# A change to a kernel

A Trainium2 kernel in raw Bass. Each change is traced through the code before it is run; then its result is given, and at the end why.

## The inputs

From the reference program:

~~~python
kernel_name = 'mk_seq_preln_d1_jaxref_r8_8eafc3'
~~~

The reference program's inputs, by name, type and shape:

~~~text
L0_attn_x: float32 [8, 512, 128]
L0_attn_in_proj_w: float32 [256, 128]
L0_attn_conv_w: float32 [128, 8]
L0_attn_conv_b: float32 [128]
L0_attn_x_proj_w: float32 [40, 128]
L0_attn_dt_proj_w: float32 [128, 8]
L0_attn_dt_proj_b: float32 [128]
L0_attn_A_log: float32 [128, 16]
L0_attn_D_param: float32 [128]
L0_attn_out_proj_w: float32 [128, 128]
L0_attn_ln1_g: float32 [128]
L0_attn_ln1_b: float32 [128]
L0_attn_ln2_g: float32 [128]
L0_attn_ln2_b: float32 [128]
L0_attn_w1: float32 [512, 128]
L0_attn_b1: float32 [512]
L0_attn_w2: float32 [128, 512]
L0_attn_b2: float32 [128]
L0_ffn_router_w: float32 [128, 8]
L0_ffn_w1: float32 [8, 128, 256]
L0_ffn_w2: float32 [8, 256, 128]
~~~

## The kernel

This version passes the check below. Parts that the changes do not touch are left out, as marked.

~~~python
import concourse.bass as bass
from concourse import mybir
from contextlib import ExitStack
FP32 = mybir.dt.float32
FP32R = mybir.dt.float32r
BF16 = mybir.dt.bfloat16
ALU = mybir.AluOpType
ACT = mybir.ActivationFunctionType
AX = mybir.AxisListType
NB, T, D = 8, 512, 128
P = 128
NT = T // P
NS = 16
KC = 8
HF = 4
NE, FE = 8, 2
PAIRS = NE // 2
WARM = 20
EPS_LN, EPS_TOP = 1e-5, 1e-9
EPS_PAIR = EPS_LN * EPS_LN / (1.0 + EPS_LN)
PAIR_GAIN = (1.0 + EPS_LN) ** -0.5
BCP = 96
V_CONVB, V_DTB, V_D, V_G1, V_B1, V_G2, V_B2, V_FB, V_ALOG = 0, 1, 2, 3, 4, 5, 6, 7, 11
NV = V_ALOG + NS
R_H, R_B = 4, 3
UNITS = [(b, 0, T) for b in range(NB - 1)] + [(NB - 1, 0, T // 2), (NB - 1, T // 2, T // 2)]
NU = len(UNITS)
FIRST_ROUND, ROUNDS = -2, NU + 3
LEAD = FIRST_ROUND + 1
def length(b):
    return UNITS[b][2]
def blocks(b):
    return UNITS[b][2] // P
def goes_on(b):
    return b < NU and UNITS[b][1] > 0
NORMS, FRONT, SCAN, MIDDLE, EXPERT, TAIL = range(6)
def stages(i):
    out = []
    for b in (i + 2, i + 1, i, i - 1, i - 2, i - 3):
        if not 0 <= b < NU:
            b = None
        out.append(b)
    return out
def rounds(body):
    for i in range(FIRST_ROUND, ROUNDS):
        body(i)
def mamba_moe(nc, x, vecs, in_wT, conv_rows, xbc_wT, xdt_w, dt_wT, out_wT, w1T, w2T, b2, router_w,
              moe_w1, moe_w2, identity, select, tie_limit, out):
    ctx = ExitStack()
    with ctx:
        def sb(name, shape, dt=FP32):
            return ctx.enter_context(nc.sbuf_tensor(name, shape, dt))
        def sem(name):
            return ctx.enter_context(nc.semaphore(name))
# ... lines 55 to 81 left out
        delta = sb("delta", [P, 2 * T])
        u = sb("u", [P, 2 * T])
        bc = sb("bc", [BCP, 2 * T], BF16)
# ... lines 85 to 108 left out
        x3T = [sb(f"x3T{k}", [P, T], FP32R) for k in range(2)]
# ... lines 110 to 124 left out
        def bank(name):
            return ctx.enter_context(nc.psum_tensor(name, [P, T], FP32))
        pBC = [bank(f"pBC{k}") for k in range(3)]
        pG = [bank("pG0"), bank("pG1")]
# ... lines 129 to 141 left out
        t1_mm, xnfull_done, xnhi_done, xnlo_done, conv_mm, xc_done = (
            sem("t1_mm"), sem("xnfull_done"), sem("xnhi_done"), sem("xnlo_done"), sem("conv_mm"), sem("xc_done"))
        convf_done, zw_split = sem("convf_done"), sem("zw_split")
        halohi_done, halolo_done = sem("halohi_done"), sem("halolo_done")
        z_mm, zs_done, bc_mm, bchi_done = sem("z_mm"), sem("zs_done"), sem("bc_mm"), sem("bchi_done")
        resid_done, midp_done, bc_done = sem("resid_done"), sem("midp_done"), sem("bc_done")
        delta_mm, delta_read, expd_done, lnd_done = sem("delta_mm"), sem("delta_read"), sem("expd_done"), sem("lnd_done")
        onepd_done, limit_done, g_done, glim_done, relu_e_done, delta_done, u_done = (
            sem("onepd_done"), sem("limit_done"), sem("g_done"), sem("glim_done"), sem("relu_e_done"),
            sem("delta_done"), sem("u_done"))
# ... lines 152 to 154 left out
        yg_done, out_mm, x1_done, xb_done, xx_done = sem("yg_done"), sem("out_mm"), sem("x1_done"), sem("xb_done"), sem("xx_done")
        t2_mm, x2T_done, hid_mm, hid_done, ffn_mm, res_done = (
            sem("t2_mm"), sem("x2T_done"), sem("hid_mm"), sem("hid_done"), sem("ffn_mm"), sem("res_done"))
        t3_mm, x3hi_done, x3T_done = sem("t3_mm"), sem("x3hi_done"), sem("x3T_done")
        m1w_split, rw_split = sem("m1w_split"), sem("rw_split")
        router_mm, rlog_done, rexp_done, rchain, cw_done = (
            sem("router_mm"), sem("rlog_done"), sem("rexp_done"), sem("rchain"), sem("cw_done"))
        ehid_mm, silu_done, eout_mm, ym_done, acc_done = (
            sem("ehid_mm"), sem("silu_done"), sem("eout_mm"), sem("ym_done"), sem("acc_done"))
# ... lines 164 to 167 left out
        crows = nc.dram_tensor("crows", (2, NS, T), FP32, kind="Internal").ap()
        def of(t, b):
            at = b % (t.shape[1] // T) * T
            return t[:, at:at + length(b)]
        def xu(b):
            at = UNITS[b][0] * T + UNITS[b][1]
            return xs[:, at:at + length(b)]
        def wide(t, b):
            return t[:, 0:length(b)]
        def weights(b):
            at = b % NB * NT * NE
            return cw[:, at:at + blocks(b) * NE]
        def tok(ap, j):
            return ap[:, j * D:(j + 1) * D]
        def B_bank(b, n):
            return pBC[(b * NS + n) % R_B]
        def state_at(st, m):
            return (st[SCAN], m) if m < NS else (st[FRONT], m - NS)
        def slot_in(st, busy, idle):
            return busy if st[SCAN] is not None else idle
        FRONT_LOADS = 9
        BACK_LOADS = 5
# ... lines 190 to 194 left out
        def _(sp):
            sp.dma_start(xs4[:, 0], xv[:, 0]).then_inc(x0_loaded, 16)
            sp.dma_start(vec[:, :], vecs).then_inc(w_loaded, 16)
            sp.dma_start(ident[:, :], identity).then_inc(w_loaded, 16)
            sp.dma_start(inw[:, :], in_wT).then_inc(w_loaded, 16)
            sp.dma_start(convb, conv_rows.unsqueeze(0).broadcast_to([P, KC, D])).then_inc(w_loaded, 16)
            sp.dma_start(xbcw[:, :], xbc_wT).then_inc(w_loaded, 16)
            sp.dma_start(xdtw[:, :], xdt_w).then_inc(w_loaded, 16)
            sp.dma_start(dtw[:, :], dt_wT).then_inc(w_loaded, 16)
            sp.dma_start(sel[:, :], select).then_inc(w_loaded, 16)
            sp.dma_start(tie[:, :], tie_limit).then_inc(w_loaded, 16)
            sp.dma_start(xs4[:, 1], xv[:, 1]).then_inc(x1_loaded, 16)
            sp.dma_start(rw[:, :], router_w).then_inc(wm_loaded, 16)
            sp.dma_start(m1w, moe_w1).then_inc(wm_loaded, 16)
            sp.dma_start(xs4[:, 2:NB], xv[:, 2:NB]).then_inc(xr_loaded, 16)
            sp.dma_start(outw[:, :], out_wT).then_inc(wb_loaded, 16)
            sp.dma_start(f1w[:, :], w1T).then_inc(wb_loaded, 16)
            sp.dma_start(f2w[:, :, :], w2T).then_inc(wb_loaded, 16)
            sp.dma_start(b2all[:, :], b2.broadcast_to([P, D])).then_inc(wb_loaded, 16)
            sp.dma_start(m2w[:, :, :, :], moe_w2).then_inc(wb_loaded, 16)
            for i in range(-1, ROUNDS):
                b = i + 1
                if b < NU:
                    sp.wait_ge(crow_done, b + 1)
                    if b >= 2:
                        sp.wait_ge(C_loaded[3], 16 * (b - 1))
                    sp.dma_start(crows[b % 2][:, 0:length(b)], crow[NS:2 * NS, 0:length(b)]).then_inc(crow_stored, 16)
                    sp.wait_ge(crow_stored, 16 * (b + 1))
                    for q in range(4):
                        if b >= 1 and q < 2:
                            sp.wait_ge(quad_added[q], 16 * b)
                        elif b >= 1:
                            sp.wait_ge(ysum_done, 2 * (b - 1) + q - 1)
                        sp.dma_start(hC[:, 4 * q:4 * q + 4, 0:length(b)],
                                     crows[b % 2:b % 2 + 1, 4 * q:4 * q + 4, 0:length(b)].broadcast_to([P, 4, length(b)])).then_inc(C_loaded[q], 16)
                b = i - 3
                if 0 <= b < NU:
                    sp.wait_ge(acc_done, (b + 1) * PAIRS)
                    batch, j = UNITS[b][0], UNITS[b][1] // P
                    sp.dma_start(ov[:, batch, j:j + blocks(b)], xs4[:, batch, j:j + blocks(b)]).then_inc(stored, 16)
            sp.wait_ge(stored, 16 * NU)
        HIDDEN_AT = [2, 4, 6, 8, 10, 12, 14, 16]
        SILU_AT = [3, 5, 7, 9, 11, 13, 15, 17]
        OUT_AT = [5, 7, 9, 11, 13, 15, 17, 19]
        ACT_WEIGHS = (0, 2, 4, 6)
        WEIGH_AT = [6, 8, 10, 12, 14, 16, 18, 20]
        CONV_AT = (14, 14, 14, 15, 15, 16, 16, 16)
        CONV_TERMS = ((0, 0), (1, 0), (0, 1))
        FFN_AT = (12, 12, 13, 13)
        BANK = dict(t1=0, conv=0, bc=0, delta=0, z=0, h3=1, t3=1, router=1, out=1, t2=1, h0=1, h1=1, h2=1, ffn=1)
        def z_bank(st):
            return slot_in(st, BANK["z"], 1 - BANK["z"])
        def ln_place(st, b):
            return wide(slot_in(st, pG[BANK["bc"]], lnd), b)
        def experts_at(slots, n, st):
            for e, slot in enumerate(slots):
                if slot < NS and slot == n and st[EXPERT] is not None:
                    yield st[EXPERT], e
                if slot >= NS and slot - NS == n and st[TAIL] is not None:
                    yield st[TAIL], e
        @block.tensor
        def _(pe):
            turns = [("t3", (1,), EXPERT, 1, x3T_done, 1, 1), ("out", (2,), MIDDLE, 1, x1_done, 1, 1),
                     ("delta", (3,), FRONT, 0, delta_read, 1, 1), ("router", (4,), EXPERT, 1, rlog_done, 1, 1),
                     ("z", (5,), FRONT, 0, zs_done, 1, 1), ("t2", (6,), MIDDLE, 1, x2T_done, 1, 1),
                     ("bc", (7,), FRONT, 0, glim_done, 1, 1), ("h0", (7,), MIDDLE, 1, hid_done, HF, 1),
                     ("h1", (8,), MIDDLE, 1, hid_done, HF, 2), ("h2", (9,), MIDDLE, 1, hid_done, HF, 3),
                     ("h3", (10,), MIDDLE, 1, hid_done, HF, 4), ("ffn", FFN_AT, MIDDLE, 1, res_done, 1, 1),
                     ("t1", (12,), NORMS, 0, xnfull_done, 1, 1), ("conv", CONV_AT, NORMS, 0, xc_done, 1, 1)]
            assert [(t[0], t[3]) for t in turns if t[3] != BANK[t[0]]] == []
            def bank_of(st, k):
                return z_bank(st) if turns[k][0] == "z" else turns[k][3]
            def wait_bank(i, k):
                for back in range(1, 2 * len(turns)):
                    j = k - back
                    r = i if j >= 0 else i - 1
                    if r < FIRST_ROUND:
                        return
                    _, _, stage, _, read, per, nth = turns[j % len(turns)]
                    b = stages(r)[stage]
                    if bank_of(stages(r), j % len(turns)) == bank_of(stages(i), k) and b is not None:
                        if read is glim_done and stages(r)[SCAN] is None:
                            read = resid_done
                        pe.wait_ge(read, b * per + nth)
                        return
            def transposes(b, dst, src, done):
                for j in range(blocks(b)):
                    last = nc.tensor.transpose(tok(dst, j), tok(src, j), ident[:, :])
                last.then_inc(done, 1)
            pe.wait_ge(w_loaded, 16 * FRONT_LOADS)
            nc.tensor.matmul(pG[0][:, 0:D], xdtw[:, :], dtw[:, :], start=True, stop=True).then_inc(deltaw_mm, 1)
            pe.wait_ge(deltaw_done, 1)
            def product(st, name, b, part):
                pg = pG[z_bank(st) if name == "z" else BANK[name]]
                if name == "router":
                    pe.wait_ge(x3T_done, b + 1)
                    if b == 0:
                        pe.wait_ge(rw_split, 2)
                    for j in range(blocks(b)):
                        for k, (a, w) in enumerate(((0, 0), (0, 1), (1, 0))):
                            last = nc.tensor.matmul(pg[:, j * NE:(j + 1) * NE], x3T[a][:, j * P:(j + 1) * P],
                                                    rwp[w][:, :], start=(k == 0), stop=(k == 2))
                    last.then_inc(router_mm, 1)
                elif name == "out":
# ... lines 299 to 301 left out
                    last.then_inc(out_mm, 1)
                elif name == "t1":
                    pe.wait_ge(norm_done[1], b + 1)
                    transposes(b, pg, xn1, t1_mm)
# ... lines 306 to 332 left out
                elif name == "delta":
                    pe.wait_ge(xc_done, b + 1)
                    nc.tensor.matmul(wide(pg, b), deltaw[:, :], of(xc, b), start=True, stop=True).then_inc(delta_mm, 1)
                elif name == "ffn":
                    if part >= blocks(b):
                        return
                    if part == 0:
                        pe.wait_ge(hid_done, HF * b + HF)
                    for k in range(HF):
                        last = nc.tensor.matmul(tok(pg, part), hid[:, k, part * P:(part + 1) * P], f2w[:, k, :],
# ... lines 343 to 345 left out
                else:
                    k = int(name[1])
                    if k == 0:
                        pe.wait_ge(x2T_done, b + 1)
                    nc.tensor.matmul(wide(pg, b), f1w[:, k * P:(k + 1) * P], wide(x2T, b), start=True, stop=True).then_inc(hid_mm, 1)
            def broadcast(row, bank, b, done):
                nc.tensor.matmul(wide(bank, b), sel[:, row:row + 1].broadcast_to([BCP, P]), of(bc, b), start=True, stop=True).then_inc(done, 1)
            def broadcast_B(b, n):
                if n == 0:
                    pe.wait_ge(bc_done, 2 * b + 2)
                if b * NS + n >= R_B:
                    pe.wait_ge(scan_done, b * NS + n - R_B + 1)
                broadcast(n, B_bank(b, n), b, B_mm)
            def expert_hidden(b, e):
                if e == 0:
                    pe.wait_ge(x3T_done, b + 1)
                    if b == 0:
                        pe.wait_ge(m1w_split, 2)
                for f in range(FE):
                    if b * NE + e >= 1:
                        pe.wait_ge(silu_done, b * NE * FE + e * FE + f - 1)
                    for k, (w, a) in enumerate(((0, 0), (1, 0), (0, 1))):
                        last = nc.tensor.matmul(wide(pH[f], b), m1wp[w][:, e, f * P:(f + 1) * P], wide(x3T[a], b),
                                                start=(k == 0), stop=(k == 2))
                    last.then_inc(ehid_mm, 1)
            def expert_out(b, e):
                pe.wait_ge(silu_done, b * NE * FE + e * FE + 2)
                if b * NE + e >= 1:
                    pe.wait_ge(ym_done, b * NE + e)
                for j in range(blocks(b)):
                    for f in range(FE):
                        last = nc.tensor.matmul(tok(pO, j), hm[:, (e % 2) * FE + f, j * P:(j + 1) * P], m2w[:, e, f, :],
                                                start=(f == 0), stop=(f == FE - 1))
                last.then_inc(eout_mm, 1)
            def experts(st, n):
                for b, e in experts_at(HIDDEN_AT, n, st):
                    expert_hidden(b, e)
                for b, e in experts_at(OUT_AT, n, st):
                    expert_out(b, e)
            def broadcasts_at(i, n):
                if i == LEAD:
                    return {13: (NS, NS + 1, NS + 2), 15: (NS + 3,)}.get(n, ())
                return () if i == LEAD + 1 and n < 2 else (n + 2,)
# ... lines 389 to 413 left out
        def _(act):
            act.wait_ge(w_loaded, 16 * FRONT_LOADS)
            act.wait_ge(deltaw_mm, 1)
            nc.scalar.activation(deltaw[:, :], pG[0][:, 0:D], ACT.Copy).then_inc(deltaw_done, 1)
            DECAYS_AFTER = {13: (16, 17, 18)}
            def decays_before(i):
                if i == NU - 2:
                    return {3: (10, 11, 12, 13, 14, 15), 14: (19, 20, 21), 15: (22, 23)}
                if i == NU - 1:
                    return {4: (8, 9, 10), 5: (11, 12), 10: (13, 14, 15)}
                if i == LEAD:
                    return {11: (16, 17), 13: (18,), 14: (19, 20, 21, 22, 23), 15: (24, 25)}
                return {3: (10, 11, 12, 13, 14, 15), 14: (19, 20, 21, 22, 23), 15: (24, 25)}
            def decay(b, n):
                if n == 0:
                    act.wait_ge(delta_done, b + 1)
                    if b == 0:
                        act.wait_ge(negA_done, 1)
                if b >= 1:
                    act.wait_ge(scan_done, (b - 1) * NS + n + 1)
                nc.scalar.activation(dA[:, n, 0:length(b)], of(delta, b), ACT.Exp,
                                     scale=negA[:, n:n + 1]).then_inc(dA_done, 1)
            def normalise(k, b, dst, src):
                h, q = (0, k) if k < 2 else (k, 0)
                act.wait_ge(shift_done[h], b + 1)
                for j in range(blocks(b)):
                    last = nc.scalar.activation(tok(dst, j), tok(src, j), ACT.Identity,
                                                scale=rstd[h][:, q, j:j + 1], bias=shift[h][:, q, j:j + 1])
                last.then_inc(norm_done[k], 1)
            def weigh(b, e):
                act.wait_ge(eout_mm, b * NE + e + 1)
                if e == 0:
                    act.wait_ge(cw_done, b + 1)
                if b * NE + e >= 1:
                    act.wait_ge(ym_done, b * NE + e)
                w = weights(b)
                for j in range(blocks(b)):
                    last = nc.scalar.activation(tok(ym[:, 0, :], j), tok(pO, j), ACT.Copy,
                                                scale=w[:, j * NE + e:j * NE + e + 1])
                last.then_inc(ym_done, 1)
            def gate(st, front):
                act.wait_ge(z_mm, front + 1)
                if front >= 2:
                    act.wait_ge(yg_done, front - 1)
                nc.scalar.activation(of(zs, front), wide(pG[z_bank(st)], front), ACT.Silu).then_inc(zs_done, 1)
            def weigh_even(st, n):
                for b, e in experts_at(WEIGH_AT, n, st):
                    if e in ACT_WEIGHS:
                        weigh(b, e)
            def normalise_input(norms):
                if norms >= 1:
                    act.wait_ge(xnhi_done, norms)
                    act.wait_ge(xnlo_done, norms)
                normalise(1, norms, xn1, xu(norms))
            def decays_and_silu(i, st, n):
# ... lines 469 to 473 left out
                for b, e in experts_at(SILU_AT, n, st):
                    for f in range(FE):
                        act.wait_ge(ehid_mm, b * NE * FE + e * FE + f + 1)
                        if b * NE + e >= 2:
                            act.wait_ge(eout_mm, b * NE + e - 1)
                        nc.scalar.activation(hm[:, (e % 2) * FE + f, 0:length(b)], wide(pH[f], b), ACT.Silu).then_inc(silu_done, 1)
                if n == 3:
                    for m in decays_before(i).get(n, ()):
# ... lines 482 to 484 left out
            def body(i):
                st = stages(i)
                norms, front, middle, expert = st[NORMS], st[FRONT], st[MIDDLE], st[EXPERT]
                for n in range(NS):
                    if norms is not None and n == (8 if i == LEAD else 11) and st[SCAN] is None:
# ... lines 490 to 492 left out
                    if norms is not None and n == (15 if i == LEAD else 11):
                        if norms >= 4:
                            act.wait_ge(x1_done, norms - 3)
                        normalise(0, norms, of(xa, norms), xu(norms))
                    if norms is not None and n == 12:
                        act.wait_ge(t1_mm, norms + 1)
                        if norms == 0:
                            act.wait_ge(gain1_done, 1)
                        nc.scalar.activation(wide(xn1, norms), wide(pG[BANK["t1"]], norms), ACT.Identity,
                                             scale=gain1[:, 0:1], bias=vec[:, V_B1:V_B1 + 1]).then_inc(xnfull_done, 1)
                        if norms == 0:
                            act.wait_ge(consts_set, 1)
                        else:
                            act.wait_ge(z_mm, norms)
                            act.wait_ge(conv_mm, norms)
                        act.wait_ge(xnfull_done, norms + 1)
                        if goes_on(norms):
                            at = length(norms - 1)
                            nc.scalar.activation(xnT[0][:, 0:KC - 1], xnT[0][:, at:at + KC - 1].bitcast(FP32), ACT.Copy).then_inc(halohi_done, 1)
                            act.wait_ge(halohi_done, sum(goes_on(k) for k in range(norms + 1)))
                        nc.scalar.activation(xnT[0][:, KC - 1:KC - 1 + length(norms)], wide(xn1, norms), ACT.Copy).then_inc(xnhi_done, 1)
                    if expert is not None and n == 1:
                        act.wait_ge(t3_mm, expert + 1)
                        if expert >= 1:
                            act.wait_ge(ehid_mm, expert * NE * FE)
                        nc.scalar.activation(wide(x3T[0], expert), wide(pG[BANK["t3"]], expert), ACT.Copy).then_inc(x3hi_done, 1)
                    if front is not None and n == 2:
                        act.wait_ge(conv_mm, front + 1)
                        if front >= 2:
                            act.wait_ge(ysum_done, 2 * front - 3)
                            act.wait_ge(u_done, front - 1)
                            act.wait_ge(delta_mm, front - 1)
                            act.wait_ge(bc_mm, front - 1)
                        nc.scalar.activation(of(xc, front), wide(pG[BANK["conv"]], front), ACT.Silu,
                                             bias=vec[:, V_CONVB:V_CONVB + 1]).then_inc(xc_done, 1)
                        if i == LEAD:
                            nc.scalar.activation(expA[:, :], vec[:, V_ALOG:V_ALOG + NS], ACT.Exp).then_inc(expA_done, 1)
                    if front is not None and n == 6 and i != LEAD:
                        gate(st, front)
                    if front is not None and n == 7:
                        act.wait_ge(bc_mm, front + 1)
                        if front >= 1:
                            act.wait_ge(crow_stored, 16 * front)
                        nc.scalar.activation(wide(crow, front), pG[BANK["bc"]][0:2 * NS, 0:length(front)], ACT.Copy).then_inc(crow_done, 1)
                        nc.scalar.activation(of(bc, front), pG[BANK["bc"]][0:BCP, 0:length(front)], ACT.Copy).then_inc(bchi_done, 1)
                    if n == 3:
                        decays_and_silu(i, st, n)
                    if front is not None and n == 3:
                        bias = vec[:, V_DTB:V_DTB + 1]
                        act.wait_ge(delta_mm, front + 1)
                        nc.scalar.activation(wide(expd, front), wide(pG[BANK["delta"]], front), ACT.Abs, bias=bias)
                        nc.scalar.activation(wide(reld, front), wide(pG[BANK["delta"]], front), ACT.Relu, bias=bias).then_inc(delta_read, 1)
                    if middle is not None and n == 6:
                        act.wait_ge(t2_mm, middle + 1)
                        nc.scalar.activation(wide(x2T, middle), wide(pG[BANK["t2"]], middle), ACT.Identity, scale=vec[:, V_G2:V_G2 + 1],
                                             bias=vec[:, V_B2:V_B2 + 1]).then_inc(x2T_done, 1)
                    if front is not None and n == 4:
                        act.wait_ge(delta_read, front + 1)
                        nc.scalar.activation(wide(expd, front), wide(expd, front), ACT.Exp, scale=-1.0).then_inc(expd_done, 1)
                    if front is not None and n == slot_in(st, 8, 4):
                        act.wait_ge(expd_done, front + 1)
                        if st[SCAN] is not None:
                            act.wait_ge(resid_done, front + 1)
                        nc.scalar.activation(ln_place(st, front), wide(expd, front), ACT.Ln, bias=1.0).then_inc(lnd_done, 1)
                        if front >= 2:
                            act.wait_ge(u_done, front - 1)
                        nc.scalar.activation(of(delta, front), wide(expd, front), ACT.Copy, bias=1.0).then_inc(onepd_done, 1)
                    if expert is not None and n == 5:
                        act.wait_ge(rlog_done, expert + 1)
                        nc.scalar.activation(rexp[:, 0:blocks(expert), :], rlog[:, 0:blocks(expert), :], ACT.Exp).then_inc(rexp_done, 1)
                    if middle is not None and n == 5:
                        if middle >= 1:
                            act.wait_ge(t3_mm, middle)
                        normalise(2, middle, xn2, x1)
                    if n != 3:
                        decays_and_silu(i, st, n)
                    if n != 14:
                        weigh_even(st, n)
                    if norms is not None and n == 10 and st[SCAN] is not None:
                        normalise_input(norms)
                    if middle is not None and 7 <= n < 7 + HF:
                        k = n - 7
                        act.wait_ge(hid_mm, middle * HF + k + 1)
                        if middle == 0:
                            act.wait_ge(m1w_split, 2)
                        nc.scalar.activation(hid[:, k, 0:length(middle)], wide(pG[BANK[f"h{k}"]], middle), ACT.Relu,
                                             bias=vec[:, V_FB + k:V_FB + k + 1]).then_inc(hid_done, 1)
                    if front is not None and n == 9:
                        act.wait_ge(resid_done, front + 1)
                        nc.scalar.activation(wide(midp, front)[64:96, :], wide(resid, front)[64:96, :], ACT.Copy).then_inc(midp_done, 1)
                        nc.scalar.activation(of(bc, front)[32:64, :], wide(resid, front)[32:64, :], ACT.Copy).then_inc(bc_done, 1)
                    for m in DECAYS_AFTER.get(n, ()) if i != LEAD else ():
                        b, m = state_at(st, m)
                        if b is not None:
                            decay(b, m)
                    if i == LEAD and n == 15:
                        gate(st, front)
                    if middle is not None and n == 15:
                        act.wait_ge(t2_mm, middle + 1)
                        normalise(3, middle, xn2, xu(middle))
            rounds(body)
        @block.vector
        def _(dve):
            for part in xnT:
                nc.vector.memset(part[:, 0:KC - 1].bitcast(FP32), 0.0)
            nc.vector.memset(neghalf[:, :, :], -0.5).then_inc(consts_set, 1)
            def split(parts, whole, done):
                nc.vector.tensor_copy(parts[0], whole).then_inc(done, 1)
                dve.wait_ge(done, 1)
                nc.vector.tensor_tensor(parts[1], whole, parts[0].bitcast(FP32), ALU.subtract).then_inc(done, 1)
            def statistics(k, b, src):
                for j in range(blocks(b)):
                    last = nc.vector.bn_stats(stat[k][:, j, :], tok(src, j))
                last.then_inc(stats_done[k], 1)
            def gather(k, b):
                dve.wait_ge(stats_done[k], b + 1)
                if b >= 1:
                    dve.wait_ge(shift_done[k], b)
                for j in range(blocks(b)):
                    last = nc.vector.bn_aggr(mv[k][:, j, :], stat[k][:, j, :])
                last.then_inc(mv_done[k], 1)
            def drive(b, n):
                if n == 0:
                    dve.wait_ge(u_done, b + 1)
                dve.wait_ge(B_mm, b * NS + n + 1)
                nc.vector.tensor_tensor(wide(B_bank(b, n), b), of(u, b), wide(B_bank(b, n), b), ALU.mult).then_inc(dBx_done, 1)
            def sum_pairs(b, q):
                a = 4 * q
                dve.wait_ge(hC_done, b * NS + 4 * q + 4)
                if q == 2:
                    dve.wait_ge(quad_added[1], 16 * (b + 1))
                nc.vector.tensor_tensor(hC[:, a:a + 2, 0:length(b)], hC[:, a:a + 2, 0:length(b)], hC[:, a + 2:a + 4, 0:length(b)], ALU.add).then_inc(quad_done, 1)
            def sum_quad(b, q):
                a = 4 * q
                dve.wait_ge(quad_done, 2 * b + q - 1)
                nc.vector.tensor_tensor(hC[:, a, 0:length(b)], hC[:, a, 0:length(b)], hC[:, a + 1, 0:length(b)], ALU.add).then_inc(quarter_done, 1)
            def sum_total(b, q):
                dve.wait_ge(quarter_done, 2 * b + q - 1)
                if q == 2:
                    if b >= 1:
                        dve.wait_ge(out_mm, b)
                    nc.vector.scalar_tensor_tensor(out=wide(ysum, b), in0=of(xc, b), scalar=vec[:, V_D:V_D + 1],
                                                   in1=hC[:, 4 * q, 0:length(b)], op0=ALU.mult, op1=ALU.add).then_inc(ysum_done, 1)
                else:
                    dve.wait_ge(ysum_done, 2 * b + q - 2)
                    nc.vector.tensor_tensor(wide(ysum, b), wide(ysum, b), hC[:, 4 * q, 0:length(b)],
                                            ALU.add).then_inc(ysum_done, 1)
            def router_head(b):
                dve.wait_ge(router_mm, b + 1)
                nt = blocks(b)
                logits = pG[BANK["router"]][:, 0:nt * NE].rearrange("p (j e) -> p j e", j=nt)
                nc.vector.tensor_reduce(rmax[:, 0:nt], logits, AX.X, ALU.max).then_inc(rchain, 1)
                dve.wait_ge(rchain, R_CHAIN * b + 1)
                nc.vector.tensor_tensor(rlog[:, 0:nt, :], logits, rmax[:, 0:nt].unsqueeze(2).broadcast_to([P, nt, NE]),
                                        ALU.subtract).then_inc(rlog_done, 1)
            def router_tail(b):
                count = [1]
                nt = blocks(b)
                def link(op):
                    count[0] += 1
                    op.then_inc(rchain, 1)
                    dve.wait_ge(rchain, R_CHAIN * b + count[0])
                def over_experts(t):
                    return t[:, 0:nt].unsqueeze(2).broadcast_to([P, nt, NE])
                dve.wait_ge(rexp_done, b + 1)
                link(nc.vector.tensor_tensor(pdif[:, 0:nt, :, :], rexp[:, 0:nt, :].unsqueeze(2).broadcast_to([P, nt, NE, NE]),
                                             rexp[:, 0:nt, :].unsqueeze(3).broadcast_to([P, nt, NE, NE]), ALU.subtract))
                before = pdif[:, 0:nt, :, :].rearrange("p t e j -> p t (e j)")
                link(nc.vector.tensor_tensor(before, before,
                                             tie[:, :].unsqueeze(1).broadcast_to([P, nt, NE * NE]), ALU.is_ge))
                nc.vector.tensor_reduce(rsum[:, 0:nt], rexp[:, 0:nt, :], AX.X, ALU.add)
                link(nc.vector.tensor_reduce(rank[:, 0:nt, :], pdif[:, 0:nt, :, :],
                                             AX.X, ALU.add))
                link(nc.vector.scalar_tensor_tensor(out=topp[:, 0:nt, :], in0=rank[:, 0:nt, :], scalar=2.0, in1=rexp[:, 0:nt, :],
                                                    op0=ALU.is_lt, op1=ALU.mult))
                link(nc.vector.tensor_reduce(tsum[:, 0:nt], topp[:, 0:nt, :], AX.X, ALU.add))
                link(nc.vector.scalar_tensor_tensor(out=tsafe[:, 0:nt], in0=rsum[:, 0:nt], scalar=EPS_TOP, in1=tsum[:, 0:nt],
                                                    op0=ALU.mult, op1=ALU.max))
                link(nc.vector.reciprocal(tinv[:, 0:nt], tsafe[:, 0:nt]))
                assert count[0] == R_CHAIN
                nc.vector.tensor_tensor(weights(b).rearrange("p (j e) -> p j e", j=nt), topp[:, 0:nt, :],
                                        over_experts(tinv), ALU.mult).then_inc(cw_done, 1)
            def weigh(b, e):
                dve.wait_ge(eout_mm, b * NE + e + 1)
                dve.wait_ge(ym_done, b * NE + e)
                if b * PAIRS + e // 2 >= 1:
                    dve.wait_ge(acc_done, b * PAIRS + e // 2)
                w = weights(b)
                for j in range(blocks(b)):
                    last = nc.vector.scalar_tensor_tensor(out=tok(ym[:, 1, :], j), in0=tok(pO, j), scalar=w[:, j * NE + e:j * NE + e + 1],
                                                          in1=tok(ym[:, 0, :], j), op0=ALU.mult, op1=ALU.add)
                last.then_inc(ym_done, 1)
            def body(i):
                st = stages(i)
                norms, front, scan, middle, expert = st[:TAIL]
                for n in range(NS):
                    b, m = state_at(st, n + 1)
                    if b is not None:
                        drive(b, m)
                    if middle is not None and n == 3:
                        dve.wait_ge(x1_done, middle + 1)
                        statistics(2, middle, wide(x1, middle))
                    if n == 0 and middle is not None:
                        sum_pairs(middle, 2)
                    if norms is not None and n == 4:
                        gather(0, norms)
                    if middle is not None and n == 15:
                        gather(3, middle)
                    if scan is not None:
                        dve.wait_ge(dBx_done, scan * NS + n + 1)
                        dve.wait_ge(dA_done, scan * NS + n + 1)
                        if NS * scan + n >= R_H:
                            dve.wait_ge(hC_done, scan * NS + n - R_H + 1)
                        if goes_on(scan):
                            dve.wait_ge(hC_done, (scan - 1) * NS + n + 1)
                        nc.vector.tensor_tensor_scan(hs[:, n % R_H, 0:length(scan)], dA[:, n, 0:length(scan)],
                                                     wide(B_bank(scan, n), scan),
                                                     carry[:, n:n + 1] if goes_on(scan) else 0.0,
                                                     ALU.mult, ALU.add).then_inc(scan_done, 1)
                    if middle is not None and n == 3:
                        gather(2, middle)
                    if n == 5 and expert is not None:
                        router_tail(expert)
                    if n == 8 and front is not None:
                        dve.wait_ge(crow_done, front + 1)
                        dve.wait_ge(bchi_done, front + 1)
                        nc.vector.tensor_tensor(wide(resid, front), pG[BANK["bc"]][0:BCP, 0:length(front)], of(bc, front),
                                                ALU.subtract).then_inc(resid_done, 1)
                    for b, e in experts_at(WEIGH_AT, n, st):
                        if e not in ACT_WEIGHS:
                            weigh(b, e)
                    if n == 0 and middle is not None:
                        sum_quad(middle, 2)
                        sum_total(middle, 2)
                        sum_pairs(middle, 3)
                        sum_quad(middle, 3)
                        sum_total(middle, 3)
                    if n == 1 and expert is not None:
                        dve.wait_ge(x3hi_done, expert + 1)
                        nc.vector.tensor_tensor(wide(x3T[1], expert), wide(pG[BANK["t3"]], expert), wide(x3T[0], expert).bitcast(FP32),
                                                ALU.subtract).then_inc(x3T_done, 1)
                    if n == 2 and middle is not None:
                        dve.wait_ge(out_mm, middle + 1)
                        if middle >= 1:
                            dve.wait_ge(xx_done, middle)
                            dve.wait_ge(norm_done[2], middle)
                        nc.vector.tensor_tensor(wide(x1, middle), of(xa, middle), wide(pG[BANK["out"]], middle), ALU.add).then_inc(x1_done, 1)
                    if n == 4:
                        if expert is not None:
                            router_head(expert)
                    if n == 11 and front is not None:
                        dve.wait_ge(midp_done, front + 1)
                        nc.vector.tensor_tensor(of(bc, front)[64:96, :], wide(resid, front)[64:96, :], wide(midp, front)[64:96, :],
                                                ALU.subtract).then_inc(bc_done, 1)
                    if n == slot_in(st, 9, 5) and front is not None:
                        dve.wait_ge(onepd_done, front + 1)
                        dve.wait_ge(lnd_done, front + 1)
                        g = ln_place(st, front)
                        nc.vector.scalar_tensor_tensor(out=g, in0=of(delta, front), scalar=-1.0, in1=g,
                                                       op0=ALU.add, op1=ALU.subtract).then_inc(g_done, 1)
                        dve.wait_ge(g_done, front + 1)
                        dve.wait_ge(limit_done, front + 1)
                        nc.vector.scalar_tensor_tensor(out=wide(lnd, front), in0=g, scalar=0.0, in1=of(u, front),
                                                       op0=ALU.max, op1=ALU.min).then_inc(glim_done, 1)
                    if n == 3 and norms is not None:
                        if i == FIRST_ROUND:
# ... lines 759 to 772 left out
                        dve.wait_ge(w_loaded, 16 * FRONT_LOADS)
                        nc.vector.tensor_scalar(gain1[:, :], vec[:, V_G1:V_G1 + 1], PAIR_GAIN, None,
                                                ALU.mult).then_inc(gain1_done, 1)
                        dve.wait_ge(convf_done, 1)
                        split([w[:, :, :] for w in convw], convf, convw_done)
                        split([w[:, :] for w in zw], inw[:, D:2 * D], zw_split)
                    if n == 14 and middle is not None:
                        dve.wait_ge(ffn_mm, middle + 1)
                        dve.wait_ge(xx_done, middle + 1)
                        nc.vector.tensor_tensor(xu(middle), xu(middle), wide(pG[BANK["ffn"]], middle), ALU.add).then_inc(res_done, 1)
                        dve.wait_ge(res_done, middle + 1)
                        statistics(3, middle, xu(middle))
            rounds(body)
        @block.gpsimd
        def _(pool):
            pool.wait_ge(consts_set, 1)
            def invert(k, b):
                pool.wait_ge(mv_done[k], b + 1)
                if b >= 1:
                    pool.wait_ge(norm_done[k], b)
                    if k == 0:
                        pool.wait_ge(norm_done[1], b)
                nt = blocks(b)
                eps = (EPS_LN, EPS_PAIR) if k == 0 else (EPS_LN,)
                for q, e in enumerate(eps):
                    nc.gpsimd.tensor_scalar(vare[k][:, q, 0:nt], mv[k][:, 0:nt, 1], e, 1.0, ALU.add, ALU.mult)
                nc.gpsimd.tensor_scalar(vare[k][:, len(eps), 0:nt], mv[k][:, 0:nt, 0], -1.0, 0.0, ALU.mult, ALU.add).then_inc(vare_done[k], 1)
                pool.wait_ge(vare_done[k], b + 1)
                nc.gpsimd.tensor_tensor(rstd[k][:, :, 0:nt], vare[k][:, 0:len(eps), 0:nt], neghalf[:, 0:len(eps), 0:nt], ALU.pow).then_inc(rstd_done[k], 1)
                pool.wait_ge(rstd_done[k], b + 1)
                nc.gpsimd.tensor_tensor(shift[k][:, :, 0:nt], rstd[k][:, :, 0:nt],
                                        vare[k][:, len(eps), 0:nt].unsqueeze(1).broadcast_to([P, len(eps), nt]),
                                        ALU.mult).then_inc(shift_done[k], 1)
            def add_pair(b, e):
                pool.wait_ge(ym_done, b * NE + e + 1)
                if b * PAIRS + e // 2 >= 1:
                    pool.wait_ge(acc_done, b * PAIRS + e // 2)
                nc.gpsimd.tensor_tensor(xu(b), xu(b), ym[:, 1, 0:length(b)], ALU.add).then_inc(acc_done, 1)
            def body(i):
                st = stages(i)
                norms, front, scan, middle = st[NORMS], st[FRONT], st[SCAN], st[MIDDLE]
                for n in range(NS):
                    if scan is not None and n in (8, 12):
# ... lines 816 to 855 left out
                    if n == slot_in(st, 10, 5) and front is not None:
                        pool.wait_ge(glim_done, front + 1)
                        pool.wait_ge(relu_e_done, front + 1)
                        nc.gpsimd.tensor_tensor(of(delta, front), wide(reld, front), wide(lnd, front), ALU.subtract).then_inc(delta_done, 1)
                        pool.wait_ge(delta_done, front + 1)
                        nc.gpsimd.tensor_tensor(of(u, front), of(delta, front), of(xc, front), ALU.mult).then_inc(u_done, 1)
                    if n == 15 and middle is not None:
                        invert(3, middle)
                    for b, e in experts_at(WEIGH_AT, n, st):
                        if e % 2 == 1:
                            add_pair(b, e)
                    if n == 12 and norms is not None:
                        pool.wait_ge(xnhi_done, norms + 1)
# ... lines 869 to 876 left out
R_CHAIN = 8
def kernel(**inputs):
# ... lines 879 to 884 left out
    columns = [g("conv_b"), g("dt_proj_b"), g("D_param"), g("ln1_g"), g("ln1_b"), g("ln2_g"), g("ln2_b")]
    columns += list(g("b1").reshape(HF, P))
    xp = g("x_proj_w")
    arrays = dict(
# ... lines 889 to 896 left out
        w1T=g("w1").T,
        w2T=g("w2").T.reshape(HF, P, D).transpose(1, 0, 2),
        b2=g("b2").reshape(1, D),
        router_w=a["L0_ffn_router_w"],
# ... lines 901 to 909 left out
    args = [nc.dram_tensor(f"in_{k}", v.shape, mybir.dt.from_np(v.dtype), kind="ExternalInput").ap()
            for k, v in arrays.items()]
    out = nc.dram_tensor("out_0", (NB, T, D), FP32, kind="ExternalOutput").ap()
# ... lines 913 to 916 left out
~~~

## The check

Each version is built for the chip and then run in the instruction-level simulator with its race detector on. The run must end, and the outputs must be finite and agree with the reference within bounds. A version can fail by a data race, a semaphore race, a deadlock, NaN or inf, wrong values, a read of memory that it has not written, or a refusal by the build. The simulator fills memory that was never written with NaN and refuses most reads of bytes that still belong to an earlier tile.

## Change 1, to the kernel above

~~~diff
--- before.py
+++ after.py
@@ -233,14 +233,14 @@
                     batch, j = UNITS[b][0], UNITS[b][1] // P
                     sp.dma_start(ov[:, batch, j:j + blocks(b)], xs4[:, batch, j:j + blocks(b)]).then_inc(stored, 16)
             sp.wait_ge(stored, 16 * NU)
-        HIDDEN_AT = [2, 4, 6, 8, 10, 12, 14, 16]
-        SILU_AT = [3, 5, 7, 9, 11, 13, 15, 17]
-        OUT_AT = [5, 7, 9, 11, 13, 15, 17, 19]
+        HIDDEN_AT = [0, 2, 4, 6, 8, 10, 12, 14]
+        SILU_AT = [1, 3, 5, 7, 9, 11, 13, 15]
+        OUT_AT = [3, 5, 7, 9, 11, 13, 15, 17]
         ACT_WEIGHS = (0, 2, 4, 6)
-        WEIGH_AT = [6, 8, 10, 12, 14, 16, 18, 20]
+        WEIGH_AT = [4, 6, 8, 10, 12, 14, 16, 18]
         CONV_AT = (14, 14, 14, 15, 15, 16, 16, 16)
         CONV_TERMS = ((0, 0), (1, 0), (0, 1))
-        FFN_AT = (12, 12, 13, 13)
+        FFN_AT = (10, 10, 11, 11)
         BANK = dict(t1=0, conv=0, bc=0, delta=0, z=0, h3=1, t3=1, router=1, out=1, t2=1, h0=1, h1=1, h2=1, ffn=1)
         def z_bank(st):
             return slot_in(st, BANK["z"], 1 - BANK["z"])
@@ -254,13 +254,14 @@
                     yield st[TAIL], e
         @block.tensor
         def _(pe):
-            turns = [("t3", (1,), EXPERT, 1, x3T_done, 1, 1), ("out", (2,), MIDDLE, 1, x1_done, 1, 1),
-                     ("delta", (3,), FRONT, 0, delta_read, 1, 1), ("router", (4,), EXPERT, 1, rlog_done, 1, 1),
-                     ("z", (5,), FRONT, 0, zs_done, 1, 1), ("t2", (6,), MIDDLE, 1, x2T_done, 1, 1),
-                     ("bc", (7,), FRONT, 0, glim_done, 1, 1), ("h0", (7,), MIDDLE, 1, hid_done, HF, 1),
-                     ("h1", (8,), MIDDLE, 1, hid_done, HF, 2), ("h2", (9,), MIDDLE, 1, hid_done, HF, 3),
-                     ("h3", (10,), MIDDLE, 1, hid_done, HF, 4), ("ffn", FFN_AT, MIDDLE, 1, res_done, 1, 1),
-                     ("t1", (12,), NORMS, 0, xnfull_done, 1, 1), ("conv", CONV_AT, NORMS, 0, xc_done, 1, 1)]
+            turns = [("router", (1,), EXPERT, 1, rlog_done, 1, 1), ("out", (2,), MIDDLE, 1, x1_done, 1, 1),
+                     ("delta", (3,), FRONT, 0, delta_read, 1, 1), ("z", (5,), FRONT, 0, zs_done, 1, 1),
+                     ("t2", (5,), MIDDLE, 1, x2T_done, 1, 1), ("h0", (6,), MIDDLE, 1, hid_done, HF, 1),
+                     ("bc", (7,), FRONT, 0, glim_done, 1, 1),
+                     ("h1", (7,), MIDDLE, 1, hid_done, HF, 2), ("h2", (8,), MIDDLE, 1, hid_done, HF, 3),
+                     ("h3", (9,), MIDDLE, 1, hid_done, HF, 4), ("ffn", FFN_AT, MIDDLE, 1, res_done, 1, 1),
+                     ("t1", (12,), NORMS, 0, xnfull_done, 1, 1), ("t3", (14,), MIDDLE, 1, x3T_done, 1, 1),
+                     ("conv", CONV_AT, NORMS, 0, xc_done, 1, 1)]
             assert [(t[0], t[3]) for t in turns if t[3] != BANK[t[0]]] == []
             def bank_of(st, k):
                 return z_bank(st) if turns[k][0] == "z" else turns[k][3]
@@ -511,11 +512,6 @@
                             nc.scalar.activation(xnT[0][:, 0:KC - 1], xnT[0][:, at:at + KC - 1].bitcast(FP32), ACT.Copy).then_inc(halohi_done, 1)
                             act.wait_ge(halohi_done, sum(goes_on(k) for k in range(norms + 1)))
                         nc.scalar.activation(xnT[0][:, KC - 1:KC - 1 + length(norms)], wide(xn1, norms), ACT.Copy).then_inc(xnhi_done, 1)
-                    if expert is not None and n == 1:
-                        act.wait_ge(t3_mm, expert + 1)
-                        if expert >= 1:
-                            act.wait_ge(ehid_mm, expert * NE * FE)
-                        nc.scalar.activation(wide(x3T[0], expert), wide(pG[BANK["t3"]], expert), ACT.Copy).then_inc(x3hi_done, 1)
                     if front is not None and n == 2:
                         act.wait_ge(conv_mm, front + 1)
                         if front >= 2:
@@ -542,7 +538,7 @@
                         act.wait_ge(delta_mm, front + 1)
                         nc.scalar.activation(wide(expd, front), wide(pG[BANK["delta"]], front), ACT.Abs, bias=bias)
                         nc.scalar.activation(wide(reld, front), wide(pG[BANK["delta"]], front), ACT.Relu, bias=bias).then_inc(delta_read, 1)
-                    if middle is not None and n == 6:
+                    if middle is not None and n == 5:
                         act.wait_ge(t2_mm, middle + 1)
                         nc.scalar.activation(wide(x2T, middle), wide(pG[BANK["t2"]], middle), ACT.Identity, scale=vec[:, V_G2:V_G2 + 1],
                                              bias=vec[:, V_B2:V_B2 + 1]).then_inc(x2T_done, 1)
@@ -557,10 +553,10 @@
                         if front >= 2:
                             act.wait_ge(u_done, front - 1)
                         nc.scalar.activation(of(delta, front), wide(expd, front), ACT.Copy, bias=1.0).then_inc(onepd_done, 1)
-                    if expert is not None and n == 5:
+                    if expert is not None and n == 3:
                         act.wait_ge(rlog_done, expert + 1)
                         nc.scalar.activation(rexp[:, 0:blocks(expert), :], rlog[:, 0:blocks(expert), :], ACT.Exp).then_inc(rexp_done, 1)
-                    if middle is not None and n == 5:
+                    if middle is not None and n == 4:
                         if middle >= 1:
                             act.wait_ge(t3_mm, middle)
                         normalise(2, middle, xn2, x1)
@@ -570,8 +566,8 @@
                         weigh_even(st, n)
                     if norms is not None and n == 10 and st[SCAN] is not None:
                         normalise_input(norms)
-                    if middle is not None and 7 <= n < 7 + HF:
-                        k = n - 7
+                    if middle is not None and 6 <= n < 6 + HF:
+                        k = n - 6
                         act.wait_ge(hid_mm, middle * HF + k + 1)
                         if middle == 0:
                             act.wait_ge(m1w_split, 2)
@@ -587,9 +583,14 @@
                             decay(b, m)
                     if i == LEAD and n == 15:
                         gate(st, front)
-                    if middle is not None and n == 15:
+                    if middle is not None and n == 13:
                         act.wait_ge(t2_mm, middle + 1)
                         normalise(3, middle, xn2, xu(middle))
+                    if middle is not None and n == 15:
+                        act.wait_ge(t3_mm, middle + 1)
+                        if middle >= 1:
+                            act.wait_ge(ehid_mm, middle * NE * FE)
+                        nc.scalar.activation(wide(x3T[0], middle), wide(pG[BANK["t3"]], middle), ACT.Copy).then_inc(x3hi_done, 1)
             rounds(body)
         @block.vector
         def _(dve):
@@ -696,7 +697,7 @@
                         sum_pairs(middle, 2)
                     if norms is not None and n == 4:
                         gather(0, norms)
-                    if middle is not None and n == 15:
+                    if middle is not None and n == 13:
                         gather(3, middle)
                     if scan is not None:
                         dve.wait_ge(dBx_done, scan * NS + n + 1)
@@ -711,7 +712,7 @@
                                                      ALU.mult, ALU.add).then_inc(scan_done, 1)
                     if middle is not None and n == 3:
                         gather(2, middle)
-                    if n == 5 and expert is not None:
+                    if n == 4 and expert is not None:
                         router_tail(expert)
                     if n == 8 and front is not None:
                         dve.wait_ge(crow_done, front + 1)
@@ -727,19 +728,18 @@
                         sum_pairs(middle, 3)
                         sum_quad(middle, 3)
                         sum_total(middle, 3)
-                    if n == 1 and expert is not None:
+                    if n == 0 and expert is not None:
                         dve.wait_ge(x3hi_done, expert + 1)
                         nc.vector.tensor_tensor(wide(x3T[1], expert), wide(pG[BANK["t3"]], expert), wide(x3T[0], expert).bitcast(FP32),
                                                 ALU.subtract).then_inc(x3T_done, 1)
+                    if n == 2 and expert is not None:
+                        router_head(expert)
                     if n == 2 and middle is not None:
                         dve.wait_ge(out_mm, middle + 1)
                         if middle >= 1:
                             dve.wait_ge(xx_done, middle)
                             dve.wait_ge(norm_done[2], middle)
                         nc.vector.tensor_tensor(wide(x1, middle), of(xa, middle), wide(pG[BANK["out"]], middle), ALU.add).then_inc(x1_done, 1)
-                    if n == 4:
-                        if expert is not None:
-                            router_head(expert)
                     if n == 11 and front is not None:
                         dve.wait_ge(midp_done, front + 1)
                         nc.vector.tensor_tensor(of(bc, front)[64:96, :], wide(resid, front)[64:96, :], wide(midp, front)[64:96, :],
@@ -776,7 +776,7 @@
                         dve.wait_ge(convf_done, 1)
                         split([w[:, :, :] for w in convw], convf, convw_done)
                         split([w[:, :] for w in zw], inw[:, D:2 * D], zw_split)
-                    if n == 14 and middle is not None:
+                    if n == 12 and middle is not None:
                         dve.wait_ge(ffn_mm, middle + 1)
                         dve.wait_ge(xx_done, middle + 1)
                         nc.vector.tensor_tensor(xu(middle), xu(middle), wide(pG[BANK["ffn"]], middle), ALU.add).then_inc(res_done, 1)
@@ -859,7 +859,7 @@
                         nc.gpsimd.tensor_tensor(of(delta, front), wide(reld, front), wide(lnd, front), ALU.subtract).then_inc(delta_done, 1)
                         pool.wait_ge(delta_done, front + 1)
                         nc.gpsimd.tensor_tensor(of(u, front), of(delta, front), of(xc, front), ALU.mult).then_inc(u_done, 1)
-                    if n == 15 and middle is not None:
+                    if n == 13 and middle is not None:
                         invert(3, middle)
                     for b, e in experts_at(WEIGH_AT, n, st):
                         if e % 2 == 1:
~~~

### Trace

**Step 1. Inventory, in diff order.**
- Tables: HIDDEN, SILU, OUT, WEIGH and FFN_AT move two slots earlier (pH, hm, pO, ym, hid, pG[1]).
- `turns`: router goes to slot 1 and leads the list. t2 goes to 5, h0 to h3 to 6..9. t3 becomes MIDDLE slot 14, ahead of conv.
- ACT: x3T[0] copy goes from expert n=1 to middle n=15. x2T goes to 5, rexp to 3, normalise(2) to 4, the hid relus to 6..9, normalise(3) to 13.
- DVE: gather(3) to 13, router_tail to 4, x3T[1] to 0, router_head to 2 before x1, residual and statistics(3) to 12.
- Pool: invert(3) to 13.

**Step 2. Index maps.** MIDDLE is i-1, EXPERT i-2, TAIL i-3. OUT slot 17 is TAIL n=1 for e=7. WEIGH slots 16 and 18 are TAIL n=0 (e=6) and n=2 (e=7). Rounds run to i=NU+2=11, where TAIL is unit 8, so the last unit drains. The printed ACT code skips `weigh_even` at n=14; even experts now sit at 4, 8, 12 and 0, so nothing is lost. All turns match `BANK`.

**Step 3. Is x3T[0] overwritten while unit middle-1 still uses it?** ACT n=15 executes `act.wait_ge(ehid_mm, middle * NE * FE)`. For middle=3 that is 48, met by unit 2's e=7 hidden product, PE slot 14 of the same round. The router product of unit 2 precedes it on PE, where matmuls complete in program order. x3T[1] is written next round after `x3hi_done >= expert+1`, which carries the same ordering. For middle=0 there is no earlier user. The waits cover both halves.

**Step 4. Bank 1 of pG.** Order is now router, out, t2, h0..h3, ffn, t3. In round 5 the router (k=0) looks back past conv in bank 0 to t3 of round 4, b=3, and waits `x3T_done >= 4`. DVE meets it at n=0 of round 5. `out` waits rlog_done 4; t2 waits x1_done; h0 waits x2T_done; h1 skips bc and waits hid_done 4b+1; ffn waits 4b+4; t3 skips t1 and waits res_done. z takes bank 1 only where SCAN is None. In LEAD (i=-1) it does, and round 0 has no other bank-1 product; no new bank-1 use precedes round 1. Each PSUM reader is named by its turn, and ACT's x3T read precedes DVE's through x3hi_done.

**Step 5. Bank 0.** The order delta, z, bc, t1, conv is unchanged, so its waits are the same values.

**Step 6. Does the t3 chain close into a cycle?** ACT 9 gives hid_done 4b+4. PE 10 and 11 give ffn. DVE 12 gives res_done and statistics. DVE 13 runs gather before its scan; its drive(14) needs the slot-12 broadcast, which needs scan 11. Pool 13 inverts, ACT 13 normalises, PE 14 transposes, ACT 15 copies, DVE 0 subtracts. Pool n=12 needs xnhi_done from ACT 12, before ACT 13. No printed link points backwards. The xx_done producer lies in omitted Pool lines, as does invert(2), so their slots stay unproven.

**Step 7. Round start.** PE 0 hidden e=0 waits `x3T_done`. DVE n=0 first needs drive(1), scan 0 and middle's sums. Broadcast 1 was issued in slot 15 of the previous round as n+2=17, and decays 0..7 at least were issued earlier. So DVE does not need work behind that hidden product. hC production is partly omitted.

**Step 8. Router against out at n=2.** Could DVE wait for `out_mm` while PE waits for `rlog_done`? DVE runs router_head before x1, so rlog_done comes first, then PE's out, then x1. The TAIL weigh of e=7 precedes the head and needs PE 1's expert_out, which needs ACT 0's weigh. The order that could deadlock is the one the hunk avoids.

**Step 9. Router tail.** ACT 3 computes rexp after rlog_done from DVE 2; DVE 4 consumes it; ACT 4 weigh e=0 waits `cw_done`. ACT 3's other needs are delta_mm at PE 3 and silu e=1 from PE 2; PE 3 out e=0 needs ym_done 8b from DVE 2. rchain remains head 1, then tail 2..8, with no other link between, since both are in DVE order. Rewriting rexp follows rlog_done, whose DVE instruction follows the former tail; its links are semaphore-waited and cw_done's operation reads topp, not rexp.

**Step 10. Expert chain.** Out e=1 (PE 5) needs ym e=0 (ACT 4); DVE 6 weighs e=1; PE 7 out e=2; ACT 8 weighs; PE 9, DVE 10, PE 11, ACT 12, PE 13, DVE 14, PE 15, ACT 0, PE 1, DVE 2. Each wait is one slot behind. For pH, hidden e=0 of b waits silu_done 16b-1 and 16b, the exact last readers. For hm, silu e=0 waits eout_mm 8b-1, done in slot 15; silu e=1 at n=3 waits 8b, done at PE 1.

**Step 11. Front half of middle.** DVE 3 gathers, ACT 4 normalises, PE 5 transposes, ACT 5 writes x2T, PE 6 h0, ACT 6 relu, through PE 9 and ACT 9. `normalise(2, ...)` waits `t3_mm >= middle`, now met in the previous round, protecting xn2. `normalise(3, ...)` waits t2_mm. hid is rewritten after hid_mm, later on PE than the former ffn. In round 1 `m1w_split` is still waited for; its producer is not printed.

**Step 12. Statistics and residual buffers.** gather(3) still waits shift_done[3] and stats_done[3]; invert(3) waits norm_done[3]. xu(middle) is read by normalise(3) at ACT 13 and rewritten by add_pair only after ym_done of e=1, which descends from x3T_done, t3_mm and norm_done[3].

**Step 13. Special rounds.** At i=NU-1=8, decays 8..12 come at ACT 4 and 5 and 13..15 at ACT 10; DVE needs 8 at n=8 and 13 at n=13. At i=9 middle=8 does t3 with its 256-column length, and round 10 routes it while SCAN and MIDDLE are None. The router's look-back finds t3 of round 9.

**Step 14. Weighing.** No printed access lacks an order. The riskiest is the early x3T[0] write, closed by `act.wait_ge(ehid_mm, middle * NE * FE)`. The leftover doubt is the slot of omitted Pool work such as xx_done, which could only turn into a deadlock. The forecast is a pass.

Verdict before the run: it passes the check (chance of passing: 88 in 100).

### Result

The version passed the check. It also gave the right result on a Trainium2 chip.

## Why change 1 passed

A near version deadlocked:

~~~text
DeadlockException: Deadlock detected!
simulate(): machine quiescent with 18 timeline(s) still parked — deadlock:
  core 0 I-102: parked on SemWait { wait: SyncWait { sync_type: semaphore, id: 200, ant_name: Some("crow_done"), wait_mode: sem_ge_imm, wait_value: Some(4), wait_reg: None }, receive_overhead_ns: 0 }
  core 0 I-2866: parked on SemWait { wait: SyncWait { sync_type: semaphore, id: 194, ant_name: Some("ehid_mm"), wait_mode: sem_ge_imm, wait_value: Some(3), wait_reg: None }, receive_overhead_ns: 8 }
[cut]
~~~

From that version to this one:

~~~diff
--- before.py
+++ after.py
@@ -733,4 +733,6 @@
                         nc.vector.tensor_tensor(wide(x3T[1], expert), wide(pG[BANK["t3"]], expert), wide(x3T[0], expert).bitcast(FP32),
                                                 ALU.subtract).then_inc(x3T_done, 1)
+                    if n == 2 and expert is not None:
+                        router_head(expert)
                     if n == 2 and middle is not None:
                         dve.wait_ge(out_mm, middle + 1)
@@ -739,7 +741,4 @@
                             dve.wait_ge(norm_done[2], middle)
                         nc.vector.tensor_tensor(wide(x1, middle), of(xa, middle), wide(pG[BANK["out"]], middle), ALU.add).then_inc(x1_done, 1)
-                    if n == 2:
-                        if expert is not None:
-                            router_head(expert)
                     if n == 11 and front is not None:
                         dve.wait_ge(midp_done, front + 1)
~~~

The tightest place is the bank-1 hand-over from router to `out`. In the new `turns`, `out` directly follows router, so `wait_bank` makes PE wait for `rlog_done` before the out product. On DVE, `x1` waits `dve.wait_ge(out_mm, middle + 1)`. The line that keeps this acyclic is `router_head(expert)` placed at n=2 ahead of `x1`: rlog_done, then out, then x1_done.

The near version had the head after `x1`. DVE then waited for out_mm, PE for rlog_done, and the only producer of rlog_done stood behind DVE's wait. This first occurs in round 2, where expert=0 and middle=1: PE waits rlog_done 1, DVE waits out_mm 2.

The two printed waits fit that round. `ehid_mm` 3 is unit 0, e=1, f=0, which ACT needs at n=3 from PE slot 2. `crow_done` 4 is SP in round 2 waiting for unit 3, whose crow ACT copies at n=7. Both are likely victims; the message shown does not print the PE/DVE pair.

The rule comes from the code: each engine's waits run in its program order. In the kernel before change 1 `out` followed t3 and waited x3T_done, from DVE n=1, while router came at slot 4, after x1.

The trace in hindsight. Step 8 decided it: it asked whether DVE could wait for `out_mm` while PE waits for `rlog_done`, and closed it by the head standing before `x1`. The near run confirms that reading. Steps 6, 7 and 11 rested partly on left-out lines (xx_done and invert(2) on Pool, hC production, the m1w_split producer); the pass settles that these do not deadlock in the simulator, and the separate chip run gave the right result. Step 14 named the x3T[0] write as riskiest; its closing line holds (middle=3 gives 48), but the near failure was at step 8's place.

To carry over. When products sharing a PSUM bank are reordered on PE, take each new predecessor's reader semaphore and check that its producer stands, in its own engine's program, before any wait on the next product.
